# A change to a kernel

A Trainium2 kernel in raw Bass. Each change is traced through the code before it is run; then its result is given, and at the end why.

## The inputs

The reference program's inputs, by name, type and shape:

~~~text
L0_attn_x: float32 [4, 512, 128]
L0_attn_norm_w: float32 [128]
L0_attn_norm_b: float32 [128]
L0_attn_in_proj_w: float32 [772, 128]
L0_attn_conv_w: float32 [512, 4]
L0_attn_conv_b: float32 [512]
L0_attn_dt_bias: float32 [4]
L0_attn_A_log: float32 [4]
L0_attn_D: float32 [4]
L0_attn_rms_w: float32 [256]
L0_attn_out_proj_w: float32 [128, 256]
L0_ffn_gate_w: float32 [8, 128]
L0_ffn_w1: float32 [8, 128, 128]
L0_ffn_b1: float32 [8, 128]
L0_ffn_w2: float32 [8, 128, 128]
L0_ffn_b2: float32 [8, 128]
L0_ffn_w3: float32 [8, 128, 128]
L0_ffn_b3: float32 [8, 128]
L0_ffn_sw1: float32 [256, 128]
L0_ffn_sw2: float32 [256, 128]
L0_ffn_sw3: float32 [128, 256]
L0_c: float32 [4, 128]
L0_wmod: float32 [128, 768]
L1_attn_W_q: float32 [128, 128]
L1_attn_W_k: float32 [128, 128]
L1_attn_W_v: float32 [128, 128]
L1_attn_W_o: float32 [128, 128]
L1_ffn_Wr: float32 [128, 8]
L1_ffn_W1: float32 [8, 128, 512]
L1_ffn_W2: float32 [8, 512, 128]
L1_c: float32 [4, 128]
L1_wmod: float32 [128, 768]
~~~

## The kernel

This version passes the check below. Parts that the changes do not touch are left out, as marked.

~~~python
from contextlib import ExitStack
import concourse.bass as bass
from concourse import mybir
F32 = mybir.dt.float32
BF16 = mybir.dt.bfloat16
ALU = mybir.AluOpType
ACT = mybir.ActivationFunctionType
AX_X = mybir.AxisListType.X
P = 128
B, S, D = 4, 512, 128
TPB = S // P
NT = B * TPB
NTOK = B * S
EPS = 1e-5
DI, HEADS, HP = 256, 4, 64
TAPS = 4
E0, E1 = 8, 8
HID = 512
NH, DK = 16, 8
QG = NH // 4
PIECES = 6
KR = 2 * PIECES * DK
NBLK = NT + E1 - 1
KM = KR + 6
VW = DK + 1
ATT_SCALE = float(DK) ** -0.5
DENSE = B * E0
NEG = -1e30
MOD1_BANK = (5, 6, 7, 1)
Z_BANK = (0, 1, 6, 7)
ROUTE0, ROUTE1 = 21, 26
CHOSEN = 2.0 ** -120
PACKS = {
    "mixw": [("cT", 8), ("wmod0", 768), ("wmod1", 768), ("norm_w", 1), ("norm_b", 1), ("in_proj", 772),
             ("conv_w", 16), ("conv_b", 4), ("dt_bias", 4), ("A_log", 4), ("D", 4), ("rms_w", 2),
             ("out_proj", 256)],
    "moe0": [("gate", 8), ("w1", 1024), ("w2", 1024), ("w3", 1024), ("b1", 8), ("b2", 8), ("b3", 8),
             ("sw1", 256), ("sw2", 256), ("sw3", 256)],
    "attn": [("wq", 128), ("wqs", 128), ("wk", 128), ("wks", 128), ("wv", 128), ("wo", 128)],
    "moe1": [("wr", 8), ("W1", 4096), ("W2", 4096)],
    "const": [("ident", 128), ("tri", 128), ("after", 128), ("cos", 512), ("sin", 512), ("iota", 8),
              ("mask", 512), ("segment", NT * E1), ("full", NT), ("block", NBLK)],
}
BPACK = [("identb", 128), ("causal", 128), ("sel0", 1024)]
def offsets(fields):
    out, at = {}, 0
    for name, width in fields:
        out[name] = (at, at + width)
        at += width
    return out, at
def adaln_kernel(nc, x_in, mixw_in, moe0_in, attn_in, moe1_in, const_in, bconst_in, kones_in, out, stop=9):
    with ExitStack() as ctx:
        def sb(name, shape, dt=F32):
            return ctx.enter_context(nc.sbuf_tensor(name, shape, dt))
        sems = {}
        def sem(name):
            if name not in sems:
                sems[name] = ctx.enter_context(nc.semaphore(name))
            return sems[name]
        ps = ctx.enter_context(nc.psum_tensor("ps", [P, 8, 512], F32))
        w = {}
        packed = {}
        for pack, fields in PACKS.items():
            off, total = offsets(fields)
            if pack == "moe1":
                continue
            t = packed[pack] = sb(pack, [P, total])
            for name, (lo, hi) in off.items():
                w[name] = t[:, lo:hi]
        off, total = offsets(BPACK)
        bconst = sb("bconst", [P, total], BF16)
        for name, (lo, hi) in off.items():
            w[name] = bconst[:, lo:hi]
        ident, identb = w["ident"], w["identb"]
        x = sb("x", [P, NT, D])
        xn = sb("xn", [P, NT, D])
        hT = sb("hT", [P, NTOK])
        siluc = sb("siluc", [P, 8])
        modT = sb("modT", [P, 6, 2, B])
        mod0 = sb("mod0", [P, B, 3 * D])
        mod1 = sb("mod1", [P, B, 4 * D])
        zeros = sb("zeros", [P, D])
        guard_tmp = sb("guard_tmp", [P, 2, 2, 2 * B])
        neghalf = sb("neghalf", [P, NT])
        ones = sb("ones", [P, P])
        LN = 5
        st = sb("st", [P, LN, NT, 6])
        mv = sb("mv", [P, LN, NT, 2])
        rs = sb("rs", [P, LN, NT])
        nmean = sb("nmean", [P, NT])
        ARENA = 30728
        KAUG = ARENA - NH * S
        arena = sb("arena", [P, ARENA])
        class Area:
            def __init__(self, room, size):
                self.room, self.size, self.at = room, size, 0
            def take(self, n, dt=F32):
                words = n if dt == F32 else n // 2
                v = self.room[:, self.at:self.at + words]
                self.at += words
                assert self.at <= self.size, self.at
                return v if dt == F32 else v.bitcast(dt)
        ar = Area(arena, ARENA)
# ... lines 104 to 113 left out
        def heads(v):
            return v.rearrange("p (k h s) -> p k h s", k=2, h=HEADS)
# ... lines 116 to 119 left out
        L = heads(ar.take(2 * HEADS * P))
        M = heads(ar.take(2 * HEADS * P))
        Gm = ar.take(2 * P).rearrange("p (k s) -> p k s", k=2)
        X = heads(ar.take(2 * DI))
# ... lines 124 to 131 left out
        ar = Area(arena, ARENA)
# ... lines 133 to 143 left out
        pr = ar.take(2 * S).rearrange("p (k t) -> p k t", k=2)
# ... lines 145 to 147 left out
        ar.at = later
# ... lines 149 to 161 left out
        used = Area(packed["mixw"], offsets(PACKS["mixw"])[1])
        ot = used.take(S)
        rden = ar.take(16).rearrange("p (q j) -> p q j", q=4)
        at = ar.take(TPB * D).rearrange("p (q h d) -> p q h d", q=TPB, h=NH)
        aT = used.take(S)
        ao = used.take(S)
        assert ar.at <= KAUG
        ar.at = later
        ar.take(12 * NT * 8)
        xb = ar.take(NBLK * D).rearrange("p (j d) -> p j d", d=D)
        xT = ar.take(2 * P).rearrange("p (k s) -> p k s", k=2)
        gs = ar.take(2 * HID).rearrange("p (k h) -> p k h", k=2)
        w1 = ar.take(2 * HID).rearrange("p (k h) -> p k h", k=2)
        ys = ar.take(NBLK * D).rearrange("p (j d) -> p j d", d=D)
        yt = ar.take(NT * D).rearrange("p (t d) -> p t d", d=D)
        dp = ar.take(6 * NT * E1).rearrange("p (i e t) -> p i e t", i=6, e=E1)
        nblk = ar.take(4 * E1).rearrange("p (i e) -> p i e", i=4)
        blk = ar.take(NBLK * E1).rearrange("p (j e) -> p j e", e=E1)
        blk1 = ar.take(NBLK).rearrange("p (j e) -> p j e", e=1)
        expert_at = sb("expert_at", [P, NBLK], mybir.dt.int32)
        pos = ar.take(NT).rearrange("p (t e) -> p t e", e=1)
        posu = sb("posu", [P, NT], mybir.dt.uint32)
        slots_x = nc.dram_tensor("slots_x", (NBLK * P, D), F32, kind="Internal").ap()
        slots_y = nc.dram_tensor("slots_y", (NBLK * P, D), F32, kind="Internal").ap()
        qkd = nc.dram_tensor("qk_parts", (B, 2, NH // 2, 2, PIECES, DK, S), BF16, kind="Internal").ap()
        block = ctx.enter_context(nc.Block())
        FINAL = {1: NT, 2: B, 3: B, 9: B}
        BLOCK_GROUPS = [slice(j, min(j + 6, NBLK)) for j in range(0, NBLK, 6)]
        RING = 3
        ring = []
        def first_pass_unit(i):
            return 3 - i // 4, i % 4
        def ring_projection(b, j):
            ring.append(((("rope", b, j), ("rope", 4 * b + j + 1)) if j < 4 else (("va", b), ("va", b + 1))))
# ... lines 196 to 198 left out
        for it in range(-2, 17):
            for i in range(8):
# ... lines 201 to 213 left out
                if it in (4, 8) and i == 6:
                    ring_projection((it + 4) // 4, 4)
        ring_at = {item: n for n, (item, _) in enumerate(ring)}
        def ring_read(engine, *item):
            engine.wait_ge(sem("ring_ps"), ring_at[item] + 1)
            return ring_at[item] % RING
        @block.sync
        def _(sp):
            sp.dma_start(x[:, :, :], x_in).then_inc(sem("ld_x"), 16)
            sp.dma_start(packed["mixw"][:, :], mixw_in).then_inc(sem("ld_mixw"), 16)
            sp.dma_start(packed["const"][:, :], const_in).then_inc(sem("ld_const"), 16)
            sp.dma_start(bconst[:, :], bconst_in).then_inc(sem("ld_bconst"), 16)
            sp.dma_start(packed["moe0"][:, :], moe0_in).then_inc(sem("ld_moe0"), 16)
            sp.dma_start(packed["attn"][:, :], attn_in).then_inc(sem("ld_attn"), 16)
            sp.wait_ge(sem("pool_const"), 3)
            sp.dma_start(slots_x.rearrange("(j p) d -> p j d", p=P), zeros[:, :].unsqueeze(1)
                         .to_broadcast([P, NBLK, D])).then_inc(sem("slots_clear"), 16)
            if stop >= 2:
                sp.wait_ge(sem("x1"), NT)
                sp.dma_start(packed["moe1"][:, :], moe1_in).then_inc(sem("ld_moe1"), 16)
            if stop >= 3:
                sp.wait_ge(sem("kaug_clear"), 1)
                for k in range(2):
                    sp.dma_start(kaug[KR:KM, k, :, :], kones_in).then_inc(sem("k_ones"), 16)
                def parts_out(b, i):
                    for a in range(2):
                        sp.wait_ge(sem(("part_hi", "part_mid", "parts")[i]), 2 * b + a + 1)
                        for c in range(PIECES):
                            if ((0, 0, 0, 1, 1, 2), (0, 1, 2, 0, 1, 0))[a][c] == i:
                                sp.dma_start(qkd[b, a, :, :, c].rearrange("r h d t -> (r h) d t"), pc[:, a, i, :])\
                                    .then_inc(sem(f"parts_out{a}"), 16)
# ... lines 245 to 273 left out
            if stop < 9:
                sp.wait_ge(sem("x_final"), FINAL[stop])
                sp.dma_start(out, x[:, :, :]).then_inc(sem("stored"), 16)
                sp.wait_ge(sem("stored"), 16)
                return
            sp.wait_ge(sem("scattered"), 16 * NT)
            slots = slots_x.rearrange("(j p) d -> p j d", p=P)
            for c, js in enumerate(BLOCK_GROUPS):
                sp.dma_start(xb[:, js, :], slots[:, js, :]).then_inc(sem(f"ld_blocks{c}"), 16)
            slots = slots_y.rearrange("(j p) d -> p j d", p=P)
            for c, js in enumerate(BLOCK_GROUPS):
                sp.wait_ge(sem("pr"), DENSE + js.stop)
                sp.dma_start(slots[:, js, :], ys[:, js, :]).then_inc(sem("ys_out"), 16)
            for b in range(B):
                sp.wait_ge(sem("x4"), b + 1)
                ts = slice(TPB * b, TPB * (b + 1))
                sp.dma_start(out[:, ts, :], x[:, ts, :]).then_inc(sem("stored"), 16)
            sp.wait_ge(sem("stored"), 16 * B)
        def ln_stats(v, k, src, b):
            for t in range(TPB * b, TPB * (b + 1)):
                v.bn_stats(st[:, k, t, :], src[:, t, :]).then_inc(sem("ln_stats"), 1)
        def ln_moments(v, k, b):
            v.wait_ge(sem("ln_stats"), NT * k + TPB * (b + 1))
            for t in range(TPB * b, TPB * (b + 1)):
                v.bn_aggr(mv[:, k, t, :], st[:, k, t, :]).then_inc(sem("ln_moments"), 1)
        def ln_rstd(pool, k, b):
            ts = slice(TPB * b, TPB * (b + 1))
            pool.wait_ge(sem("ln_moments"), NT * k + TPB * (b + 1))
            if k == 0:
                pool.tensor_scalar(nmean[:, ts], mv[:, k, ts, 0], -1.0, None, ALU.mult)
            pool.tensor_scalar(rs[:, k, ts], mv[:, k, ts, 1], EPS, None, ALU.add).then_inc(sem("ln_var"), 1)
            pool.wait_ge(sem("ln_var"), B * k + b + 1)
            pool.tensor_tensor(rs[:, k, ts], rs[:, k, ts], neghalf[:, ts], ALU.pow).then_inc(sem("ln_rstd"), 1)
        def ln_apply(v, k, src, dst, b):
            v.wait_ge(sem("ln_rstd"), B * k + b + 1)
            for t in range(TPB * b, TPB * (b + 1)):
                v.tensor_scalar(dst[:, t, :], src[:, t, :], mv[:, k, t, 0:1], rs[:, k, t:t + 1],
                                ALU.subtract, ALU.mult).then_inc(sem("ln_out"), 1)
        @block.gpsimd
        def _(pool):
            pool.memset(neghalf[:, :], -0.5).then_inc(sem("pool_const"), 1)
            pool.memset(ones[:, :], 1.0).then_inc(sem("pool_const"), 1)
            pool.memset(zeros[:, :], 0.0).then_inc(sem("pool_const"), 1)
            pool.wait_ge(sem("pool_const"), 2)
            for b in range(B):
                ln_rstd(pool, 0, b)
            for b in range(B):
                ln_rstd(pool, 1, b)
            pool.wait_ge(sem("ld_const"), 16)
            pool.wait_ge(sem("ld_mixw"), 16)
            pool.wait_ge(sem("decay_in"), 1)
# ... lines 325 to 334 left out
                    pool.tensor_tensor(Dx[:, k], x3, w["D"].unsqueeze(2).to_broadcast([P, HEADS, HP]),
                                       ALU.mult).then_inc(sem("Dx"), 1)
# ... lines 337 to 363 left out
            for i in range(32):
                n, e = divmod(i, E0)
                ts = slice(n * S, (n + 1) * S)
                pool.wait_ge(sem("pr"), i + 1)
                if e == 0:
                    pool.tensor_copy(yacc[:, ts], pr[:, i % 2, :]).then_inc(sem("yacc"), 1)
                else:
                    pool.wait_ge(sem("yacc"), i)
                    pool.tensor_tensor(yacc[:, ts], yacc[:, ts], pr[:, i % 2, :], ALU.add).then_inc(sem("yacc"), 1)
            if stop == 2:
                pool.wait_ge(sem("x2"), B)
# ... lines 375 to 396 left out
                for i in (2 * b, 2 * b + 1):
                    a = i % 2
                    pool.wait_ge(sem("part_mid"), i + 1)
                    pool.tensor_tensor(pc[:, a, 2, :], qk[:, a, :], pc[:, a, 1, :], ALU.subtract)\
                        .then_inc(sem("parts"), 1)
            if stop > 3:
                for b in range(1, B):
                    ln_rstd(pool, 4, b)
                pool.wait_ge(sem("posu"), 1)
                pool.wait_ge(sem("h4"), B)
                pool.wait_ge(sem("slots_clear"), 16)
                for t in range(NT):
                    pool.indirect_dma_start(out=slots_x[:, :], out_offset=bass.IndirectOffsetOnAxis(
                        ap=posu[:, t:t + 1], axis=0), in_=xn[:, t, :], in_offset=None).then_inc(sem("scattered"), 16)
                pool.wait_ge(sem("ys_out"), 16 * len(BLOCK_GROUPS))
                for t in range(NT):
                    pool.indirect_dma_start(out=yt[:, t, :], out_offset=None, in_=slots_y[:, :],
                                            in_offset=bass.IndirectOffsetOnAxis(ap=posu[:, t:t + 1], axis=0))\
                        .then_inc(sem(f"gathered{t // TPB}"), 16)
        @block.scalar
        def _(act):
            act.wait_ge(sem("ld_mixw"), 16)
            act.activation(siluc[:, :], w["cT"], ACT.Silu).then_inc(sem("siluc"), 1)
            for b in range(B):
                act.wait_ge(sem("ln_rstd"), b + 1)
                for t in range(TPB * b, TPB * (b + 1)):
                    act.activation(h[:, t, :], x[:, t, :], ACT.Identity, bias=nmean[:, t:t + 1])\
                        .then_inc(sem("h_centered"), 1)
# ... lines 425 to 438 left out
            def to_tokens(b):
                for c in range(3):
                    m = 3 * b + c
                    act.wait_ge(sem("xs_ps"), m + 1)
                    src = ps[:, 6 + m % 2, :].rearrange("p (t d) -> p t d", t=TPB)
                    ts = slice(TPB * b, TPB * (b + 1))
                    dst = xs[:, ts, c * P:(c + 1) * P] if c < 2 else Bt[:, ts, :]
                    act.activation(dst, src, ACT.Identity).then_inc(sem("xs_tok"), 1)
# ... lines 447 to 471 left out
            def decays(t):
                k = t % 2
                if t >= 2:
                    act.wait_ge(sem("seg_ps"), t - 1)
                for hh in range(HEADS):
                    act.activation(ua[:, k, hh, :], w["tri"], ACT.Identity, scale=av[:, t, hh:hh + 1])\
                        .then_inc(sem("ua"), 1)
# ... lines 479 to 502 left out
            def hT_evac(k, layer, scale, bias, bank=6):
                for b in range(B):
                    act.wait_ge(sem("xnT_ps"), B * (k - 1) + b + 1)
                    act.activation(hT[:, b * S:(b + 1) * S], ps[:, bank + b % 2, :], ACT.Identity,
                                   scale=modT[:, scale, layer, b:b + 1], bias=modT[:, bias, layer, b:b + 1])\
                        .then_inc(sem("hT"), 1)
# ... lines 509 to 511 left out
            for i in range(32):
# ... lines 513 to 519 left out
                if i >= 2:
                    act.wait_ge(sem("pr"), i - 1)
                act.activation(s3[:, i % 2, :], ps[:, 4 + i % 2, :], ACT.Identity, bias=w["b3"][:, e:e + 1])\
                    .then_inc(sem("s3"), 1)
# ... lines 524 to 533 left out
            def part_hi(b, a):
                act.wait_ge(sem("qk"), 2 * b + a + 1)
                if b >= 1:
                    act.wait_ge(sem(f"parts_out{a}"), 16 * PIECES * b)
                act.activation(pc[:, a, 0, :], qk[:, a, :], ACT.Identity).then_inc(sem("part_hi"), 1)
            def part_mid(b, a):
                act.wait_ge(sem("res"), 2 * b + a + 1)
                act.activation(pc[:, a, 1, :], qk[:, a, :], ACT.Identity).then_inc(sem("part_mid"), 1)
            def probs(u):
                kt = 3 - (u % 8) // 2
                n = S - kt * P
                k = u % 2
                act.wait_ge(sem("st_ps"), u + 1)
                if u >= 3:
                    act.wait_ge(sem("pv"), u - 2)
                act.activation(pt[:, u % 3, :, 0:n], ps[:, 4 + 2 * k:6 + 2 * k, 0:n], ACT.Exp,
                               scale=ATT_SCALE).then_inc(sem("probs"), 1)
# ... lines 551 to 586 left out
            for j in range(NBLK):
                act.wait_ge(sem("p1_ps"), DENSE + j + 1)
                if j >= 2:
                    act.wait_ge(sem("p2_ps"), DENSE + j - 1)
                act.activation(gs[:, j % 2, :], ps[:, j % 2, :], ACT.Gelu).then_inc(sem("h1"), 1)
        @block.vector
        def _(v):
# ... lines 594 to 601 left out
            def step(ins):
                n[0] += 1
                ins.then_inc(sem("mod_step"), 1)
                v.wait_ge(sem("mod_step"), n[0])
# ... lines 606 to 609 left out
            step(v.scalar_tensor_tensor(out=g, in0=guard_tmp[:, 1], scalar=0.25, in1=guard_tmp[:, 0], op0=ALU.max,
                                        op1=ALU.mult))
            v.tensor_scalar(g, g, 2.0, None, ALU.mult).then_inc(sem("modT"), 1)
            v.tensor_scalar(modT[:, 1:5:3], modT[:, 1:5:3], 1.0, None, ALU.add).then_inc(sem("modT"), 1)
            for i in range(B + 3):
                if i < B:
                    b, ts = i, slice(TPB * i, TPB * (i + 1))
                    v.wait_ge(sem("h_normed"), TPB * (b + 1))
                    v.wait_ge(sem("mod0"), b + 1)
                    v.tensor_tensor(h[:, ts, :], h[:, ts, :], mod0[:, b, D:2 * D].unsqueeze(1)
                                    .to_broadcast([P, TPB, D]), ALU.mult).then_inc(sem("h_scaled"), 1)
                if 0 <= i - 1 < B:
                    b, ts = i - 1, slice(TPB * (i - 1), TPB * i)
                    v.wait_ge(sem("h_scaled"), b + 1)
                    v.tensor_tensor(h[:, ts, :], h[:, ts, :], mod0[:, b, 0:D].unsqueeze(1)
                                    .to_broadcast([P, TPB, D]), ALU.add).then_inc(sem("h"), 1)
                if 0 <= i - 2 < B:
                    v.wait_ge(sem("h"), i - 1)
                    ln_stats(v, 1, h, i - 2)
                if 0 <= i - 3:
                    ln_moments(v, 1, i - 3)
            for b in range(B):
                ln_apply(v, 1, h, xn, b)
            d = [dtv[:, i, :, :] for i in range(8)]
            def softplus():
                m = 0
                v.wait_ge(sem("dt_ps"), 1)
                v.tensor_tensor(d[0], ps[:, 7, 0:NT * HEADS].rearrange("p (t h) -> p t h", t=NT),
                                w["dt_bias"].unsqueeze(1).to_broadcast([P, NT, HEADS]), ALU.add)\
                    .then_inc(sem("dt_step"), 1)
                yield
                v.wait_ge(sem("dt_step"), 1)
                v.scalar_tensor_tensor(out=d[1], in0=d[0], scalar=-1.0, in1=d[0], op0=ALU.mult,
                                       op1=ALU.min).then_inc(sem("dt_nabs"), 1)
                yield
                for _ in range(10):
                    yield
                v.wait_ge(sem("dt_exp"), 1)
                chain = [lambda: v.tensor_scalar(d[3], d[2], 2.0, None, ALU.add),
                         lambda: v.reciprocal(d[4], d[3]),
                         lambda: v.tensor_tensor(d[3], d[2], d[4], ALU.mult),
                         lambda: v.tensor_tensor(d[4], d[3], d[3], ALU.mult),
                         lambda: v.tensor_scalar(d[5], d[4], 1.0 / 15.0, None, ALU.mult)]
                for k in (13, 11, 9, 7, 5, 3):
                    chain.append(lambda k=k: v.scalar_tensor_tensor(out=d[5], in0=d[5], scalar=1.0 / k, in1=d[4],
                                                                    op0=ALU.add, op1=ALU.mult))
                chain += [lambda: v.scalar_tensor_tensor(out=d[6], in0=d[5], scalar=1.0, in1=d[3], op0=ALU.add,
                                                         op1=ALU.mult),
                          lambda: v.tensor_scalar(d[5], d[0], 0.0, None, ALU.max),
                          lambda: v.scalar_tensor_tensor(out=d[7], in0=d[6], scalar=2.0, in1=d[5], op0=ALU.mult,
                                                         op1=ALU.add)]
                for m, ins in enumerate(chain):
                    v.wait_ge(sem("dt_step"), m + 1)
                    ins().then_inc(sem("dt_step"), 1)
                    yield
                v.wait_ge(sem("dt_step"), len(chain) + 1)
                v.wait_ge(sem("dt_exp"), 2)
                v.scalar_tensor_tensor(out=av[:, :, :], in0=d[7], scalar=-1.0,
                                       in1=eA[:, :].unsqueeze(1).to_broadcast([P, NT, HEADS]),
                                       op0=ALU.mult, op1=ALU.mult).then_inc(sem("decay_in"), 1)
                yield
# ... lines 671 to 691 left out
            def bc(a):
                return a.unsqueeze(2).to_broadcast([P, HEADS, HP])
# ... lines 694 to 782 left out
            def rstep(ins):
                nr[0] += 1
                ins.then_inc(sem("route"), 1)
                v.wait_ge(sem("route"), nr[0])
            def bc8(a):
                return a.to_broadcast([P, NT, 8])
            iota = w["iota"].unsqueeze(1).to_broadcast([P, NT, 8])
            def first_of_largest(src, top, hot, tmp, tmp1):
                rstep(v.tensor_reduce(top, src, AX_X, ALU.max))
                rstep(v.tensor_tensor(tmp, src, bc8(top), ALU.is_ge))
                rstep(v.tensor_tensor(tmp, tmp, iota, ALU.mult))
                rstep(v.tensor_reduce(tmp1, tmp, AX_X, ALU.max))
                rstep(v.tensor_tensor(hot, tmp, bc8(tmp1), ALU.is_equal))
# ... lines 796 to 813 left out
            def wT_evac(name):
                for b in range(B):
                    v.wait_ge(sem(f"{name}_ps"), b + 1)
                    v.tensor_copy(wT[:, b * S:(b + 1) * S], ps[:, 6 + b % 2, 0:256].bitcast(BF16))\
                        .then_inc(sem(name), 1)
            wT_evac("wT0")
            def weigh(i):
                n = i // E0
                v.wait_ge(sem("wbc_ps"), i + 1)
                if i >= 2:
                    v.wait_ge(sem("p3_ps"), i - 1)
                v.tensor_tensor(xm[:, i % 2, :], hT[:, n * S:(n + 1) * S], ps[:, i % 2, :], ALU.mult)\
                    .then_inc(sem("xm"), 1)
            def mask(i):
                v.wait_ge(sem("s3"), i + 1)
                v.scalar_tensor_tensor(out=s3[:, i % 2, :], in0=ps[:, i % 2, :], scalar=0.0, in1=s3[:, i % 2, :],
                                       op0=ALU.is_gt, op1=ALU.mult).then_inc(sem("s3_masked"), 1)
            def product(i):
                e = i % E0
                v.wait_ge(sem("p2_ps"), i + 1)
                v.wait_ge(sem("s3_masked"), i + 1)
                if i >= 2:
                    v.wait_ge(sem("yacc"), i - 1)
                v.scalar_tensor_tensor(out=pr[:, i % 2, :], in0=ps[:, 6 + i % 2, :], scalar=w["b2"][:, e:e + 1],
                                       in1=s3[:, i % 2, :], op0=ALU.add, op1=ALU.mult).then_inc(sem("pr"), 1)
            weigh(0)
            for i in range(33):
# ... lines 841 to 897 left out
            def rope(b, j):
                k = ring_read(v, "rope", b, j)
                if b >= 1:
                    v.wait_ge(sem("qk"), 2 * (b - 1) + j // 2 + 1)
                v.tensor_tensor(ropet[:, j, :], ps[:, k, :], w[("cos", "sin")[j % 2]], ALU.mult)\
                    .then_inc(sem("rope"), 1)
            def values(b):
                k = ring_read(v, "va", b)
                v.wait_ge(sem("va_clear"), 2)
                if b >= 2:
                    v.wait_ge(sem("pv"), 32 * (b - 1))
                v.tensor_copy(va[:, b % 2, :, :, 0:DK], ps[:, k, :].rearrange("p (t h d) -> p t h d", t=TPB, h=NH))\
                    .then_inc(sem("va"), 1)
            def maximum(s, i):
                qt, j = first_pass_unit(i)
                n = P * (qt + 1)
                k = ring_read(v, "mx", s, i)
                if i == 0 and s >= 2:
                    v.wait_ge(sem("m_parts"), 4 * (s - 1))
                if 16 * s + i >= 2:
                    v.wait_ge(sem("mx"), 16 * s + i - 1)
                v.tensor_tensor_reduce(out=junk[:, i % 2, 0:n], in0=ps[:, k, 0:n], in1=w["mask"][:, (3 - qt) * P:4 * P],
                                       scale=1.0, scalar=3 * NEG, op0=ALU.add, op1=ALU.max,
                                       accum_out=mx[:, s % 2, qt, j:j + 1]).then_inc(sem("mx"), 1)
# ... lines 922 to 937 left out
            def o_norm(s):
                b, g = divmod(s, QG)
                k = ring_read(v, "oT", s)
                o4 = ps[:, k, :].rearrange("p (q j d) -> p q j d", q=4, j=4)
                if s >= 1:
                    v.wait_ge(sem("at"), s)
                v.reciprocal(rden[:, :, :], o4[:, :, :, DK]).then_inc(sem("rden"), 1)
                v.wait_ge(sem("rden"), s + 1)
                if g == 0 and b >= 1:
                    v.wait_ge(sem("aT"), b)
                v.tensor_tensor(at[:, :, 4 * g:4 * g + 4, :], o4[:, :, :, 0:DK],
                                rden[:, :, :].unsqueeze(3).to_broadcast([P, 4, 4, DK]), ALU.mult).then_inc(sem("at"), 1)
            def attn_out(b):
                k = ring_read(v, "ao", b)
                tt = slice(TPB * b, TPB * (b + 1))
                v.tensor_tensor(ao[:, :].rearrange("p (t d) -> p t d", t=TPB),
                                ps[:, k, :].rearrange("p (t d) -> p t d", t=TPB),
                                mod1[:, b, 0:D].unsqueeze(1).to_broadcast([P, TPB, D]), ALU.mult).then_inc(sem("ao"), 1)
                v.wait_ge(sem("ao"), b + 1)
                v.tensor_tensor(x[:, tt, :], x[:, tt, :], ao[:, :].rearrange("p (t d) -> p t d", t=TPB), ALU.add)\
                    .then_inc(sem("x3"), 1)
# ... lines 959 to 996 left out
            rstep(v.tensor_tensor_scan(flat[1], w["segment"], flat[0], 0.0, ALU.mult, ALU.add))
# ... lines 998 to 1002 left out
            rstep(v.tensor_tensor(d[3], d[1], d[0], ALU.subtract))
            rstep(v.scalar_tensor_tensor(out=d[4], in0=nblk[:, 2, :].unsqueeze(2).to_broadcast([P, E1, NT]),
                                         scalar=float(P), in1=d[3], op0=ALU.mult, op1=ALU.add))
            rstep(v.tensor_tensor(d[4], d[4], rank, ALU.add))
            rstep(v.tensor_tensor(d[5], d[4], q[5].rearrange("p t e -> p e t"), ALU.mult))
            rstep(v.tensor_reduce(pos, d[5].rearrange("p e t -> p t e"), AX_X, ALU.add))
            v.tensor_scalar(posu[:, :], pos[:, :, 0], -1.0, None, ALU.add).then_inc(sem("posu"), 1)
            rstep(v.tensor_tensor(blk[:, :, :], nblk[:, 1, :].unsqueeze(1).to_broadcast([P, NBLK, E1]),
                                  w["block"].unsqueeze(2).to_broadcast([P, NBLK, E1]), ALU.is_le))
            rstep(v.tensor_reduce(blk1, blk[:, :, :], AX_X, ALU.add))
            v.tensor_scalar(expert_at[:, :], blk1[:, :, 0], float(E1 - 1), float(HID), ALU.min, ALU.mult)\
                .then_inc(sem("expert_at"), 1)
            rstep(v.scalar_tensor_tensor(out=q[6], in0=q[5], scalar=NEG, in1=q[4], op0=ALU.mult, op1=ALU.add))
            rstep(v.tensor_reduce(one[8], q[6], AX_X, ALU.max))
            v.tensor_tensor(rt[:, 9, :, 0], rt[:, 8, :, 0], rt[:, 2, :, 0], ALU.subtract).then_inc(sem("top_diff"), 1)
            v.wait_ge(sem("top_exp"), 1)
            rstep(v.tensor_scalar(rt[:, 11, :, 0], rt[:, 10, :, 0], 1.0, None, ALU.add))
            v.reciprocal(wtop[:, :], rt[:, 11, :, 0]).then_inc(sem("wtop"), 1)
            v.wait_ge(sem("expert_at"), 1)
            for i in range(-1, NBLK + 1):
                if 0 <= i + 1 < NBLK:
                    j = i + 1
                    if j >= 2:
                        v.wait_ge(sem("p1_ps"), DENSE + j - 1)
                    at_w = v.value_load(expert_at[0:1, j:j + 1], min_val=0, max_val=(E1 - 1) * HID)
                    v.tensor_copy(w1[:, j % 2, :], w["W1"][:, bass.ds(at_w, HID)]).then_inc(sem("w1"), 1)
                    v.wait_ge(sem("xT_ps"), j + 1)
                    v.tensor_copy(xT[:, j % 2, :], ps[:, 2 + j % 2, 0:P]).then_inc(sem("xT"), 1)
                if 0 <= i - 1 < NBLK:
                    j = i - 1
                    v.wait_ge(sem("p2_ps"), DENSE + j + 1)
                    v.tensor_copy(ys[:, j, :], ps[:, 6 + j % 2, 0:D]).then_inc(sem("pr"), 1)
            v.wait_ge(sem("wtop"), 1)
            for b in range(B):
                ts = slice(TPB * b, TPB * (b + 1))
                v.wait_ge(sem(f"gathered{b}"), 16 * TPB)
                for t in range(TPB * b, TPB * (b + 1)):
                    v.scalar_tensor_tensor(out=yt[:, t, :], in0=yt[:, t, :], scalar=wtop[:, t:t + 1],
                                           in1=mod1[:, b, 3 * D:4 * D], op0=ALU.mult, op1=ALU.mult)\
                        .then_inc(sem("y_weighted"), 1)
                v.wait_ge(sem("y_weighted"), TPB * (b + 1))
                v.tensor_tensor(x[:, ts, :], x[:, ts, :], yt[:, ts, :], ALU.add).then_inc(sem("x4"), 1)
        @block.tensor
        def _(pe):
            pe.wait_ge(sem("siluc"), 1)
# ... lines 1048 to 1052 left out
            mm.then_inc(sem("modT_ps"), 1)
            pe.wait_ge(sem("ld_const"), 16)
            pe.wait_ge(sem("modT"), 2)
            for b in range(B):
                for n, c in enumerate((0, 1, 2)):
                    mm = pe.matmul(ps[:, 1 + b, n * D:(n + 1) * D], modT[:, c, 0, b:b + 1].to_broadcast([P, P]), ident,
                                   start=True, stop=True)
# ... lines 1060 to 1067 left out
            def transposes(k, b, bank=6):
                pe.wait_ge(sem("ln_out"), NT * (k - 1) + TPB * (b + 1))
                if b >= 2:
                    pe.wait_ge(sem("hT"), B * (k - 1) + b - 1)
                for i in range(TPB):
                    mm = pe.transpose(ps[:, bank + b % 2, i * P:(i + 1) * P], xn[:, TPB * b + i, :], ident)
                mm.then_inc(sem("xnT_ps"), 1)
# ... lines 1075 to 1077 left out
            def to_tokens(b):
                for c in range(3):
                    m = 3 * b + c
                    pe.wait_ge(sem("xbc_silu"), 4 * b + c + 1)
                    if m >= 2:
                        pe.wait_ge(sem("xs_tok"), m - 1)
                    elif m == 1:
                        pe.wait_ge(sem("dt_step"), 1)
                    for i in range(TPB):
                        mm = pe.transpose(ps[:, 6 + m % 2, i * P:(i + 1) * P],
                                          xcT[:, c, b * S + i * P:b * S + (i + 1) * P], ident)
                    mm.then_inc(sem("xs_ps"), 1)
# ... lines 1090 to 1180 left out
            def router(k, weights, name):
                for b in range(B + 1):
                    if b < B:
                        if k == 4:
                            pe.wait_ge(sem("h4"), b + 1)
                        transposes(k, b)
                    if b >= 1:
                        pe.wait_ge(sem("hT"), B * (k - 1) + b)
                        for t in range(TPB * (b - 1), TPB * b):
                            mm = pe.matmul(ps[:, 5, 8 * t:8 * t + 8], hT[:, t * P:(t + 1) * P], weights, start=True,
                                           stop=True)
                mm.then_inc(sem(name), 1)
            def weights_T(ready, name):
                pe.wait_ge(sem("route"), ready)
                for b in range(B):
                    if b >= 2:
                        pe.wait_ge(sem(name), b - 1)
                    for i in range(TPB):
                        mm = pe.transpose(ps[:, 6 + b % 2, i * 64:(i + 1) * 64].bitcast(BF16), wp[:, TPB * b + i, :],
                                          identb)
                    mm.then_inc(sem(f"{name}_ps"), 1)
# ... lines 1202 to 1208 left out
            def spread(i):
                n, e = divmod(i, E0)
                pe.wait_ge(sem("wT0"), n + 1)
                if i >= 2:
                    pe.wait_ge(sem("s3_masked"), i - 1)
                    pe.wait_ge(sem("xm"), i - 1)
                pe.matmul(ps[:, i % 2, :], w["sel0"][0:96, e * P:(e + 1) * P], wT[0:96, n * S:(n + 1) * S],
                          start=True, stop=True).then_inc(sem("wbc_ps"), 1)
            def expert_out(i):
                e = i % E0
                pe.wait_ge(sem("h1"), i + 1)
                if i >= 2:
                    pe.wait_ge(sem("pr"), i - 1)
                elif i == 0:
                    pe.wait_ge(sem("wT0"), B)
                pe.matmul(ps[:, 6 + i % 2, :], w["w2"][:, e * D:(e + 1) * D], gT[:, i % 2, :], start=True,
                          stop=True).then_inc(sem("p2_ps"), 1)
# ... lines 1226 to 1243 left out
            def shared_out(j):
                n, i = divmod(j, 2)
                pe.wait_ge(sem("sg"), j + 1)
                if j == 0:
                    pe.wait_ge(sem("pr"), 32)
                pe.matmul(ps[:, Z_BANK[n], :], w["sw3"][:, i * D:(i + 1) * D],
                          xm[:, j % 2, :], start=(i == 0), stop=(i == 1)).then_inc(sem("z_acc"), 1)
# ... lines 1251 to 1279 left out
            def ring_bank(*item):
                n = ring_at[item]
                if n >= RING:
                    reader, count = ring[n - RING][1]
                    pe.wait_ge(sem(reader), count)
                return n % RING
            def project(b, j):
                k = ring_bank("rope", b, j)
                pe.matmul(ps[:, k, :], w[("wq", "wqs", "wk", "wks")[j]], hT[:, b * S:(b + 1) * S], start=True,
                          stop=True).then_inc(sem("ring_ps"), 1)
            def project_values(b):
                k = ring_bank("va", b)
                for i in range(TPB):
                    t = TPB * b + i
                    mm = pe.matmul(ps[:, k, i * P:(i + 1) * P], hT[:, t * P:(t + 1) * P], w["wv"], start=True,
                                   stop=True)
                mm.then_inc(sem("ring_ps"), 1)
            def scores(s, i):
                b, g = divmod(s, QG)
                qt, j = first_pass_unit(i)
                n = P * (qt + 1)
                if g == 0 and i == 0:
                    pe.wait_ge(sem(f"aug{b % 2}"), 16 * 3 * (b // 2 + 1))
                    pe.wait_ge(sem("k_ones"), 32)
                k = ring_bank("mx", s, i)
                pe.matmul(ps[:, k, 0:n], qaug[0:KR, b % 2, 2 * g + j // 2, qt * P:(qt + 1) * P],
                          kaug[0:KR, b % 2, 4 * g + j, 0:n], start=True, stop=True).then_inc(sem("ring_ps"), 1)
            def maxima_T(s):
                pe.wait_ge(sem("m_parts"), 4 * (s + 1))
                k = ring_bank("mT", s)
                for qt in range(4):
                    mm = pe.transpose(ps[0:12, k, 64 * qt:64 * (qt + 1)].bitcast(BF16),
                                      mpc[:, s % 2, qt].rearrange("p j i -> p (j i)"), identb)
                mm.then_inc(sem("ring_ps"), 1)
# ... lines 1314 to 1343 left out
            def o_T(s):
                pe.wait_ge(sem("ot"), s + 1)
                k = ring_bank("oT", s)
                for qt in range(4):
                    mm = pe.transpose(ps[:, k, qt * P:(qt + 1) * P], ot[:, qt * P:(qt + 1) * P], ident)
                mm.then_inc(sem("ring_ps"), 1)
            def a_T(b):
                pe.wait_ge(sem("at"), 4 * (b + 1))
                k = ring_bank("aT", b)
                for qt in range(4):
                    mm = pe.transpose(ps[:, k, qt * P:(qt + 1) * P], at[:, qt].rearrange("p h d -> p (h d)"), ident)
                mm.then_inc(sem("ring_ps"), 1)
            def attn_out(b):
                pe.wait_ge(sem("aT"), b + 1)
                k = ring_bank("ao", b)
                for qt in range(4):
                    mm = pe.matmul(ps[:, k, qt * P:(qt + 1) * P], aT[:, qt * P:(qt + 1) * P], w["wo"], start=True,
                                   stop=True)
                mm.then_inc(sem("ring_ps"), 1)
# ... lines 1363 to 1393 left out
            hot = rt[:, 5].rearrange("p t e -> p e t")
            pe.matmul(ps[:, 7, 0:NT * E1], w["tri"], hot, start=True, stop=True)
            pe.matmul(ps[:, 7, NT * E1:2 * NT * E1], ones[:, :], hot, start=True, stop=True).then_inc(sem("rank_ps"), 1)
            pe.wait_ge(sem("expert_at"), 1)
            at_w = {}
            for i in range(-1, NBLK + 1):
                if 0 <= i + 1 < NBLK:
                    j = i + 1
                    for c, js in enumerate(BLOCK_GROUPS):
                        if js.start == j:
                            pe.wait_ge(sem(f"ld_blocks{c}"), 16)
                    if j >= 2:
                        pe.wait_ge(sem("xT"), j - 1)
                    pe.transpose(ps[:, 2 + j % 2, 0:P], xb[:, j, :], ident).then_inc(sem("xT_ps"), 1)
                if 0 <= i < NBLK:
                    j = i
                    at_w[j] = pe.value_load(expert_at[0:1, j:j + 1], min_val=0, max_val=(E1 - 1) * HID)
                    pe.wait_ge(sem("xT"), j + 1)
                    pe.wait_ge(sem("w1"), j + 1)
                    if j >= 2:
                        pe.wait_ge(sem("h1"), DENSE + j - 1)
                    for q in range(4):
                        mm = pe.matmul(ps[:, j % 2, q * P:(q + 1) * P], w1[:, j % 2, q * P:(q + 1) * P],
                                       xT[:, j % 2, :], start=True, stop=True)
                    mm.then_inc(sem("p1_ps"), 1)
                if 0 <= i - 1 < NBLK:
                    j = i - 1
                    pe.wait_ge(sem("h1"), DENSE + j + 1)
                    if j >= 2:
                        pe.wait_ge(sem("pr"), DENSE + j - 1)
                    elif j == 0:
                        pe.wait_ge(sem("posu"), 1)
                    for q in range(4):
                        mm = pe.matmul(ps[:, 6 + j % 2, 0:D], gs[:, j % 2, q * P:(q + 1) * P],
                                       w["W2"][:, bass.ds(at_w[j] + q * D, D)], start=(q == 0), stop=(q == 3))
                    mm.then_inc(sem("p2_ps"), 1)
def shape_constants():
    import numpy as np
    k = np.arange(P)
    pos = np.arange(S, dtype=np.float32)
    inv = np.float32(10000.0) ** (-np.arange(0, DK, 2, dtype=np.float32) / np.float32(DK))
    ang = (pos[:, None] * inv[None, :]).astype(np.float32)
    d = np.arange(P) % DK
    cos = np.cos(ang)[:, d // 2].T
    sin = np.sin(ang)[:, d // 2].T * np.where(d % 2 == 0, -1.0, 1.0)[:, None]
    mask = np.zeros((P, 4 * P), np.float32)
    mask[:, 3 * P:4 * P] = np.where(k[None, :] > k[:, None], NEG, 0.0)
    const = {
        "ident": np.eye(P), "tri": k[:, None] <= k[None, :], "after": k[:, None] > k[None, :],
        "cos": cos, "sin": sin, "iota": np.broadcast_to(8.0 - np.arange(8), (P, 8)), "mask": mask,
        "segment": np.broadcast_to(np.arange(NT * E1) % NT > 0, (P, NT * E1)),
        "full": np.broadcast_to(P * np.arange(NT), (P, NT)),
        "block": np.broadcast_to(np.arange(NBLK), (P, NBLK)),
    }
    sel0 = np.zeros((P, 8, P))
    for e in range(8):
        for piece in range(3):
            sel0[8 * piece + e, e, :] = 1.0
    bconst = {
        "identb": np.eye(P), "causal": np.where(k[:, None] > k[None, :], NEG, 0.0),
        "sel0": sel0.reshape(P, -1),
    }
    fc = np.concatenate([np.asarray(const[n], np.float32) for n, _ in PACKS["const"]], axis=1)
    bc = np.concatenate([np.asarray(bconst[n], np.float32) for n, _ in BPACK], axis=1).astype(np.dtype("bfloat16"))
    kones = np.zeros((6, NH, S), np.float32)
    kones[0:3, 0::2] = 1.0
    kones[3:6, 1::2] = 1.0
    return fc, bc, kones.astype(np.dtype("bfloat16"))
def lay_out(i):
    import numpy as np
    a = {k: np.asarray(v) for k, v in i.items()}
    def rows(v):
        return np.broadcast_to(v, (P, v.shape[-1]))
    def cols(v):
        return v.reshape(-1, P).T
    def experts(wt):
        return wt.transpose(2, 0, 1).reshape(P, -1)
# ... lines 1471 to 1502 left out
def kernel(**inputs):
    import concourse.bacc as bacc
    import numpy as np
    from concourse.bass_utils import run_bass_kernel_spmd
    nc = bacc.Bacc("TRN2", target_bir_lowering=False, num_devices=1)
    arrays = lay_out(inputs)
    args = {n: nc.dram_tensor(n, v.shape, mybir.dt.from_np(v.dtype), kind="ExternalInput").ap()
            for n, v in arrays.items()}
    out = nc.dram_tensor("y_out", (P, NT, D), F32, kind="ExternalOutput").ap()
    adaln_kernel(nc, out=out, **args)
    got = run_bass_kernel_spmd(nc, [arrays], core_ids=[0]).results[0]["y_out"]
    return np.ascontiguousarray(np.asarray(got).transpose(1, 0, 2)).reshape(B, S, D)
~~~

## The check

Each version is built for the chip and then run in the instruction-level simulator with its race detector on. The run must end, and the outputs must be finite and agree with the reference within bounds. A version can fail by a data race, a semaphore race, a deadlock, NaN or inf, wrong values, a read of memory that it has not written, or a refusal by the build. The simulator fills memory that was never written with NaN and refuses most reads of bytes that still belong to an earlier tile.

## Change 1, to the kernel above

~~~diff
--- before.py
+++ after.py
@@ -30,6 +30,7 @@
 Z_BANK = (0, 1, 6, 7)
 ROUTE0, ROUTE1 = 21, 26
 CHOSEN = 2.0 ** -120
+ROW = D + 4
 PACKS = {
     "mixw": [("cT", 8), ("wmod0", 768), ("wmod1", 768), ("norm_w", 1), ("norm_b", 1), ("in_proj", 772),
              ("conv_w", 16), ("conv_b", 4), ("dt_bias", 4), ("A_log", 4), ("D", 4), ("rms_w", 2),
@@ -39,7 +40,7 @@
     "attn": [("wq", 128), ("wqs", 128), ("wk", 128), ("wks", 128), ("wv", 128), ("wo", 128)],
     "moe1": [("wr", 8), ("W1", 4096), ("W2", 4096)],
     "const": [("ident", 128), ("tri", 128), ("after", 128), ("cos", 512), ("sin", 512), ("iota", 8),
-              ("mask", 512), ("segment", NT * E1), ("full", NT), ("block", NBLK)],
+              ("mask", 512), ("segment", NT * E1), ("full", NT), ("block", NBLK), ("number", NT), ("spare", NBLK)],
 }
 BPACK = [("identb", 128), ("causal", 128), ("sel0", 1024)]
 def offsets(fields):
@@ -73,13 +74,14 @@
             w[name] = bconst[:, lo:hi]
         ident, identb = w["ident"], w["identb"]
         x = sb("x", [P, NT, D])
-        xn = sb("xn", [P, NT, D])
+        rows = sb("rows", [P, NT, ROW])
+        xn = rows[:, :, 0:D]
         hT = sb("hT", [P, NTOK])
         siluc = sb("siluc", [P, 8])
         modT = sb("modT", [P, 6, 2, B])
         mod0 = sb("mod0", [P, B, 3 * D])
         mod1 = sb("mod1", [P, B, 4 * D])
-        zeros = sb("zeros", [P, D])
+        zeros = sb("zeros", [P, ROW])
         guard_tmp = sb("guard_tmp", [P, 2, 2, 2 * B])
         neghalf = sb("neghalf", [P, NT])
         ones = sb("ones", [P, P])
@@ -168,7 +170,7 @@
         assert ar.at <= KAUG
         ar.at = later
         ar.take(12 * NT * 8)
-        xb = ar.take(NBLK * D).rearrange("p (j d) -> p j d", d=D)
+        xb = ar.take(NBLK * ROW).rearrange("p (j d) -> p j d", d=ROW)
         xT = ar.take(2 * P).rearrange("p (k s) -> p k s", k=2)
         gs = ar.take(2 * HID).rearrange("p (k h) -> p k h", k=2)
         w1 = ar.take(2 * HID).rearrange("p (k h) -> p k h", k=2)
@@ -181,8 +183,10 @@
         expert_at = sb("expert_at", [P, NBLK], mybir.dt.int32)
         pos = ar.take(NT).rearrange("p (t e) -> p t e", e=1)
         posu = sb("posu", [P, NT], mybir.dt.uint32)
-        slots_x = nc.dram_tensor("slots_x", (NBLK * P, D), F32, kind="Internal").ap()
-        slots_y = nc.dram_tensor("slots_y", (NBLK * P, D), F32, kind="Internal").ap()
+        spare = ar.take(NBLK)
+        token_at = sb("token_at", [P, NBLK], mybir.dt.uint32)
+        slots_x = nc.dram_tensor("slots_x", (NBLK * P, ROW), F32, kind="Internal").ap()
+        tokens_y = nc.dram_tensor("tokens_y", (1 + NTOK + NBLK * P, D), F32, kind="Internal").ap()
         qkd = nc.dram_tensor("qk_parts", (B, 2, NH // 2, 2, PIECES, DK, S), BF16, kind="Internal").ap()
         block = ctx.enter_context(nc.Block())
         FINAL = {1: NT, 2: B, 3: B, 9: B}
@@ -227,7 +231,7 @@
             sp.dma_start(packed["attn"][:, :], attn_in).then_inc(sem("ld_attn"), 16)
             sp.wait_ge(sem("pool_const"), 3)
             sp.dma_start(slots_x.rearrange("(j p) d -> p j d", p=P), zeros[:, :].unsqueeze(1)
-                         .to_broadcast([P, NBLK, D])).then_inc(sem("slots_clear"), 16)
+                         .to_broadcast([P, NBLK, ROW])).then_inc(sem("slots_clear"), 16)
             if stop >= 2:
                 sp.wait_ge(sem("x1"), NT)
                 sp.dma_start(packed["moe1"][:, :], moe1_in).then_inc(sem("ld_moe1"), 16)
@@ -280,10 +284,10 @@
             slots = slots_x.rearrange("(j p) d -> p j d", p=P)
             for c, js in enumerate(BLOCK_GROUPS):
                 sp.dma_start(xb[:, js, :], slots[:, js, :]).then_inc(sem(f"ld_blocks{c}"), 16)
-            slots = slots_y.rearrange("(j p) d -> p j d", p=P)
-            for c, js in enumerate(BLOCK_GROUPS):
-                sp.wait_ge(sem("pr"), DENSE + js.stop)
-                sp.dma_start(slots[:, js, :], ys[:, js, :]).then_inc(sem("ys_out"), 16)
+            sp.wait_ge(sem("returned"), 16 * NBLK)
+            for b in range(B):
+                sp.dma_start(yt[:, TPB * b:TPB * (b + 1), :], tokens_y[1 + b * S:1 + (b + 1) * S, :]
+                             .rearrange("(t p) d -> p t d", p=P)).then_inc(sem(f"ld_y{b}"), 16)
             for b in range(B):
                 sp.wait_ge(sem("x4"), b + 1)
                 ts = slice(TPB * b, TPB * (b + 1))
@@ -403,16 +407,18 @@
                 for b in range(1, B):
                     ln_rstd(pool, 4, b)
                 pool.wait_ge(sem("posu"), 1)
+                pool.wait_ge(sem("numbers"), 2)
                 pool.wait_ge(sem("h4"), B)
                 pool.wait_ge(sem("slots_clear"), 16)
                 for t in range(NT):
                     pool.indirect_dma_start(out=slots_x[:, :], out_offset=bass.IndirectOffsetOnAxis(
-                        ap=posu[:, t:t + 1], axis=0), in_=xn[:, t, :], in_offset=None).then_inc(sem("scattered"), 16)
-                pool.wait_ge(sem("ys_out"), 16 * len(BLOCK_GROUPS))
-                for t in range(NT):
-                    pool.indirect_dma_start(out=yt[:, t, :], out_offset=None, in_=slots_y[:, :],
-                                            in_offset=bass.IndirectOffsetOnAxis(ap=posu[:, t:t + 1], axis=0))\
-                        .then_inc(sem(f"gathered{t // TPB}"), 16)
+                        ap=posu[:, t:t + 1], axis=0), in_=rows[:, t, :], in_offset=None).then_inc(sem("scattered"), 16)
+                for j in range(NBLK):
+                    pool.wait_ge(sem("pr"), DENSE + j + 1)
+                    pool.wait_ge(sem("token_at"), j // 6 + 1)
+                    pool.indirect_dma_start(out=tokens_y[:, :], out_offset=bass.IndirectOffsetOnAxis(
+                        ap=token_at[:, j:j + 1], axis=0), in_=ys[:, j, :], in_offset=None)\
+                        .then_inc(sem("returned"), 16)
         @block.scalar
         def _(act):
             act.wait_ge(sem("ld_mixw"), 16)
@@ -630,6 +636,10 @@
                     ln_moments(v, 1, i - 3)
             for b in range(B):
                 ln_apply(v, 1, h, xn, b)
+            v.wait_ge(sem("ld_const"), 16)
+            v.tensor_copy(rows[:, :, D], w["number"]).then_inc(sem("numbers"), 1)
+            v.tensor_copy(rows[:, :, D + 1:ROW], zeros[:, 0:1].unsqueeze(1).to_broadcast([P, NT, ROW - D - 1]))\
+                .then_inc(sem("numbers"), 1)
             d = [dtv[:, i, :, :] for i in range(8)]
             def softplus():
                 m = 0
@@ -1020,6 +1030,14 @@
             v.reciprocal(wtop[:, :], rt[:, 11, :, 0]).then_inc(sem("wtop"), 1)
             v.wait_ge(sem("expert_at"), 1)
             for i in range(-1, NBLK + 1):
+                for c, js in enumerate(BLOCK_GROUPS):
+                    if i == js.start:
+                        v.wait_ge(sem(f"ld_blocks{c}"), 16)
+                        v.scalar_tensor_tensor(out=spare[:, js], in0=xb[:, js, D], scalar=0.0, in1=w["spare"][:, js],
+                                               op0=ALU.is_equal, op1=ALU.mult).then_inc(sem("spare"), 1)
+                        v.wait_ge(sem("spare"), c + 1)
+                        v.tensor_tensor(token_at[:, js], spare[:, js], xb[:, js, D], ALU.add)\
+                            .then_inc(sem("token_at"), 1)
                 if 0 <= i + 1 < NBLK:
                     j = i + 1
                     if j >= 2:
@@ -1035,7 +1053,7 @@
             v.wait_ge(sem("wtop"), 1)
             for b in range(B):
                 ts = slice(TPB * b, TPB * (b + 1))
-                v.wait_ge(sem(f"gathered{b}"), 16 * TPB)
+                v.wait_ge(sem(f"ld_y{b}"), 16)
                 for t in range(TPB * b, TPB * (b + 1)):
                     v.scalar_tensor_tensor(out=yt[:, t, :], in0=yt[:, t, :], scalar=wtop[:, t:t + 1],
                                            in1=mod1[:, b, 3 * D:4 * D], op0=ALU.mult, op1=ALU.mult)\
@@ -1404,7 +1422,7 @@
                             pe.wait_ge(sem(f"ld_blocks{c}"), 16)
                     if j >= 2:
                         pe.wait_ge(sem("xT"), j - 1)
-                    pe.transpose(ps[:, 2 + j % 2, 0:P], xb[:, j, :], ident).then_inc(sem("xT_ps"), 1)
+                    pe.transpose(ps[:, 2 + j % 2, 0:P], xb[:, j, 0:D], ident).then_inc(sem("xT_ps"), 1)
                 if 0 <= i < NBLK:
                     j = i
                     at_w[j] = pe.value_load(expert_at[0:1, j:j + 1], min_val=0, max_val=(E1 - 1) * HID)
@@ -1444,6 +1462,8 @@
         "segment": np.broadcast_to(np.arange(NT * E1) % NT > 0, (P, NT * E1)),
         "full": np.broadcast_to(P * np.arange(NT), (P, NT)),
         "block": np.broadcast_to(np.arange(NBLK), (P, NBLK)),
+        "number": 1 + k[:, None] + P * np.arange(NT)[None, :],
+        "spare": 1 + NTOK + k[:, None] + P * np.arange(NBLK)[None, :],
     }
     sel0 = np.zeros((P, 8, P))
     for e in range(8):
~~~

### Trace

1. Hunks in order.
 - `ROW = D + 4` = 132.
 - The const pack gains `number` (16 columns) and `spare` (23).
 - `rows` [P,16,132] replaces `xn`, which becomes its view 0:128. `zeros` becomes [P,132].
 - `xb` takes 23*132 words.
 - `spare` (arena), `token_at` (uint32) and `slots_x` with 132 columns are set up. `tokens_y` [1+2048+2944, 128] replaces `slots_y`.
 - The clearing DMA is 132 wide.
 - SP: the `ys_out` stores go. A wait `returned` >= 16*23 and four loads of `yt` on `ld_y{b}` arrive.
 - Pool: a wait `numbers` >= 2, scatters of whole `rows`, and 23 scatters of `ys` to `tokens_y` in place of 16 gathers.
 - Vector: two copies into columns 128 to 131, `spare`/`token_at` arithmetic per block group, and a final wait on `ld_y{b}`.
 - PE: the transpose reads `xb[:, j, 0:D]`.
 - `shape_constants`: two arrays.

2. Space. Printed SBUF tensors before the change, in words: mixw 2608, moe0 3872, attn 768, const 2095, bconst 640, x, xn and hT 6144, siluc 8, modT 48, mod0 1536, mod1 2048, zeros 128, guard_tmp 32, neghalf 16, ones 128, st/mv/rs/nmean 736, arena 30728, expert_at and posu 39. That is 51574 words, or 206296 bytes. The change adds 64+4+39+23 = 130 words, giving 206816 bytes. The Trainium skill (SBUF) gives about 208 KiB usable, so about 6,000 bytes remain for allocations on left-out lines such as `wtop`. Those cannot be added up, but growth is 520 bytes.

3. Arena. After `ar.at = later`: 1536+3036+256+1024+1024+2944+2048+768+32+184+23+16+23 = 12914 words, 115 more than before. The start `later` is on a left-out line; the assertion needs `later` <= 17814. Could a shifted area now cover a live one? Areas taken after `later` are distinct from each other. Older attention buffers under them are used by work preceding the routing chain: the layer-4 statistics follow `x3`, which comes after the attention reads. The added 115 words meet dead attention buffers too, as far as printed lines show.

4. `zeros` on Vector: `v.tensor_copy(rows[:, :, D + 1:ROW], zeros[:, 0:1]...)` has no wait on `pool_const`. Is the memset finished? Vector has already run `ln_apply(v, 1, ...)`, waiting `ln_rstd` >= 5 to 8. Pool increments `ln_rstd` on instructions issued after all three memsets. Per the Trainium skill (GPSIMD engine), an instruction completes only when all eight cores are done, and each core takes its share of N+1 after its share of N. Completion of a later Pool instruction therefore covers the zeros memset. The edge exists.

5. `number` on Vector: `v.wait_ge(sem("ld_const"), 16)` stands immediately before the copy, and `number` lies in that pack. The output is [P,16] with step 132 and the input is [P,16]. The second copy is [P,16,3] from a doubly broadcast single column. Both are fp32 in SBUF, so legal.

6. Who else touches columns 128 to 131? Every later `ln_apply` writes `xn`, columns 0:128. PE transposes of layer 1 read `xn[:, TPB*b+i, :]`, also 0:128, so they share no bytes with the copies while running beside them. The numbers survive until the scatter. Left-out uses of `xn` now meet a view with row step 132; printed uses index it by tile.

7. Scatter into `slots_x`. Pool waits `posu`, `numbers` >= 2 (exactly two increments, both by Vector), `h4` and `slots_clear`. The source is 132 contiguous words and the destination row is 132. The clear covers [P,23,132] from a `zeros` of 132 columns, after `pool_const` >= 3. An unused slot thus carries number 0, and a used one carries 1+p+128*t.

8. `xb` load. SP waits `scattered` >= 256, then loads four groups: 0:6, 6:12, 12:18, 18:23. Widths match at 132. PE takes 0:D, 128 columns, into `0:P` of bank 2 or 3: the shape is unchanged.

9. `token_at` by hand. At i=-1 no group starts. At i=0, Vector waits `ld_blocks0` >= 16, writes `spare[:, 0:6]`, waits `spare` >= 1, writes `token_at[:, 0:6]` and makes its semaphore 1. At i=6 the semaphore reaches 2, at 12 it is 3, at 18 it is 4. The last start, 18, lies inside -1..23. Used slot: 0*spare + number. Empty slot: 1*spare + 0. The same-engine read after write is closed by the wait `spare` >= c+1. Does the conversion lose anything? The maximum is 1+2048+127+128*22 = 4992, exact in fp32.

10. Bounds and uniqueness. `tokens_y` has 1+2048+2944 = 4993 rows, so 4992 is the last row. Tokens use 1..2048 and empty slots 2049..4992, each determined by (p, j), so no index repeats. The skill's DMA warning about duplicated scatter indices is met. Row 0 is neither written nor read.

11. Pool return loop. j=0: `pr` >= 33 and `token_at` >= 1. The `pr` increment is `v.tensor_copy(ys[:, j, :], ...)` at i=1, after `token_at` 1. j=6: `pr` >= 39 at i=7 and `token_at` >= 2 at i=6. j=22: `pr` >= 55 at i=23 and `token_at` >= 22//6+1 = 4. All counts are reached. Increments on each semaphore come from one engine in order.

12. Deadlock? Vector at i=6 waits `ld_blocks1`. SP issues all four loads after `scattered` alone, without waiting for Vector in between. `scattered` needs `posu` and `numbers`, both earlier on Vector. At i=-1 Vector already waits `xT_ps` >= 1, which needs group 0. No cycle.

13. Removed pairs. `ys_out` lost both stores and its wait; `gathered{b}` lost its increments and the Vector wait. No printed wait on either remains. `slots_y` has no printed user left.

14. Final load. SP waits `returned` >= 368 = 16*23, every scatter's full count, so the data has landed; the skill (DMA) makes the full completion count the valid order. Rows 1+512b.. viewed as (t p) give row 1+512b+128t'+p, equal to `number` of global tile 4b+t'. Every one has been written, since every token owns a slot. `ld_y{b}` gets 16 once, and Vector waits 16 before writing `yt` in place.

15. Values. `ys` of a zero row stays finite and goes to spare rows only. `number` and `spare` follow the order in PACKS, since `fc` iterates over it, and their widths, NT and NBLK, match those in PACKS. The two local names `rows` sit in different functions.

16. Weighing. No fault was found. The riskiest new access is the read of `tokens_y` after data-dependent scatters, closed by `sp.wait_ge(sem("returned"), 16 * NBLK)` and the unique in-range indices of step 10. Next is the `zeros` read, ordered through `ln_rstd`. Residual doubt lies with `later`, left-out allocations and left-out uses of `xn`. The forecast is a pass.

Verdict before the run: it passes the check (chance of passing: 88 in 100).

### Result

The version passed the check.

## Why change 1 passed

A near version failed with a data race:

~~~text
RaceCondition: Single-core race (core 0)
WRITE(tokens_y) without proper synchronization with prior op WRITE(tokens_y) that updates returned to 48, but this WRITE only waited on returned >= 0. Both are SDMA packets (numbered per (queue, engine) ring, over the whole run, in the order their producers registered them): prior is packets on SWDGE queue 0 (qPoolDynamic) engines 11,12,13,14,15 (#18 on engine 0); current is packets on SWDGE queue 0 (qPoolDynamic) engines 8,9,10,11,12,13,14,15 (#20 on engine 0): the two DMAs spray these bytes over their engines differently (or the simulator does not know which engine moves which byte of one of [cut]
[cut]
~~~

From that version to this one:

~~~diff
--- before.py
+++ after.py
@@ -41,5 +41,5 @@
     "moe1": [("wr", 8), ("W1", 4096), ("W2", 4096)],
     "const": [("ident", 128), ("tri", 128), ("after", 128), ("cos", 512), ("sin", 512), ("iota", 8),
-              ("mask", 512), ("segment", NT * E1), ("full", NT), ("block", NBLK), ("number", NT)],
+              ("mask", 512), ("segment", NT * E1), ("full", NT), ("block", NBLK), ("number", NT), ("spare", NBLK)],
 }
 BPACK = [("identb", 128), ("causal", 128), ("sel0", 1024)]
@@ -184,7 +184,8 @@
         pos = ar.take(NT).rearrange("p (t e) -> p t e", e=1)
         posu = sb("posu", [P, NT], mybir.dt.uint32)
+        spare = ar.take(NBLK)
         token_at = sb("token_at", [P, NBLK], mybir.dt.uint32)
         slots_x = nc.dram_tensor("slots_x", (NBLK * P, ROW), F32, kind="Internal").ap()
-        tokens_y = nc.dram_tensor("tokens_y", (1 + NTOK, D), F32, kind="Internal").ap()
+        tokens_y = nc.dram_tensor("tokens_y", (1 + NTOK + NBLK * P, D), F32, kind="Internal").ap()
         qkd = nc.dram_tensor("qk_parts", (B, 2, NH // 2, 2, PIECES, DK, S), BF16, kind="Internal").ap()
         block = ctx.enter_context(nc.Block())
@@ -1033,5 +1034,9 @@
                     if i == js.start:
                         v.wait_ge(sem(f"ld_blocks{c}"), 16)
-                        v.tensor_copy(token_at[:, js], xb[:, js, D]).then_inc(sem("token_at"), 1)
+                        v.scalar_tensor_tensor(out=spare[:, js], in0=xb[:, js, D], scalar=0.0, in1=w["spare"][:, js],
+                                               op0=ALU.is_equal, op1=ALU.mult).then_inc(sem("spare"), 1)
+                        v.wait_ge(sem("spare"), c + 1)
+                        v.tensor_tensor(token_at[:, js], spare[:, js], xb[:, js, D], ALU.add)\
+                            .then_inc(sem("token_at"), 1)
                 if 0 <= i + 1 < NBLK:
                     j = i + 1
@@ -1459,4 +1464,5 @@
         "block": np.broadcast_to(np.arange(NBLK), (P, NBLK)),
         "number": 1 + k[:, None] + P * np.arange(NT)[None, :],
+        "spare": 1 + NTOK + k[:, None] + P * np.arange(NBLK)[None, :],
     }
     sel0 = np.zeros((P, 8, P))
~~~

The weak place is the run of 23 Pool scatters into `tokens_y`. Between two of them Pool waits on `pr` and `token_at`, never on `returned`, so nothing orders their writes. The Trainium skill's DMA page says nothing orders DMAs across the 16 engines, so the rows written must differ.

In the near version `token_at` was a plain copy of column D of `xb`. A slot with no token still holds the cleared 0, so every empty slot aimed at row 0 of `tokens_y`. The message shows a write of `tokens_y` that only waited on `returned >= 0`, against a prior one that raised `returned` to 48 = 3*16. That prior write is likely the scatter of j=2, and the shared row is likely row 0; the message does not name the row.

Here `op0=ALU.is_equal, op1=ALU.mult` with `w["spare"]` gives an empty slot the index 2049 + p + 128*j, and a used slot keeps 1 to 2048. The largest index is 4992, inside 4993 rows. No two scatters meet, and `sp.wait_ge(sem("returned"), 16 * NBLK)` puts all of them before the loads of `yt`. The rule of distinct rows comes from the message and that page.

The trace in hindsight. Step 10 decided it: no index repeats over all (p, j), which closes the near version's fault, though it cites the warning about repeats within one DMA and not the missing wait between DMAs. Step 14 closes the read side. Step 13 is false in "lost both stores"; the removed loop issued one store per block group, four in all. These counts hold: 206816 bytes, 12914 arena words, last index 4992, `returned` 368. Steps 2 and 3 rested on left-out allocations, on `later` and on an unseen end of the attention reads; step 6 covered only printed uses of `xn`. The pass settles these doubts for the build and the simulator. The chip was not run.

To carry over. When a gather is turned into several indirect scatters with no wait between them, list the row that every entry names, padding entries included, and check that no row repeats within one DMA or across them.
